# A change to a kernel

A Trainium2 kernel in raw Bass. Each change is traced through the code before it is run; then its result is given, and at the end why.

## The inputs

The reference program's inputs, by name, type and shape:

~~~text
x: float32 [8, 512, 32, 32]
L0_conv_in_w: float32 [512, 512]
L0_conv_in_b: float32 [512]
L0_conv_c1_w: float32 [256, 256]
L0_conv_c1_b: float32 [256]
L0_conv_c2_w: float32 [256, 256, 2, 2]
L0_conv_c2_b: float32 [256]
L0_conv_c3_w: float32 [256, 256, 2, 2]
L0_conv_c3_b: float32 [256]
L0_conv_out_w: float32 [512, 256]
L0_conv_out_b: float32 [512]
L0_conv_xw1: float32 [40, 256]
L0_conv_dtw1: float32 [256, 8]
L0_conv_dtb1: float32 [256]
L0_conv_Al1: float32 [256, 16]
L0_conv_Dv1: float32 [256]
L0_conv_g1: float32 [256]
L0_conv_be1: float32 [256]
L0_conv_xw2: float32 [40, 256]
L0_conv_dtw2: float32 [256, 8]
L0_conv_dtb2: float32 [256]
L0_conv_Al2: float32 [256, 16]
L0_conv_Dv2: float32 [256]
L0_conv_g2: float32 [256]
L0_conv_be2: float32 [256]
L0_conv_xw3: float32 [40, 256]
L0_conv_dtw3: float32 [256, 8]
L0_conv_dtb3: float32 [256]
L0_conv_Al3: float32 [256, 16]
L0_conv_Dv3: float32 [256]
L0_conv_g3: float32 [256]
L0_conv_be3: float32 [256]
L1_conv_qkv_w: float32 [1536, 512]
L1_conv_h_pos: float32 [32, 1, 512]
L1_conv_w_pos: float32 [1, 32, 512]
L2_conv_dw_w: float32 [512, 1, 3, 3]
L2_conv_dw_b: float32 [512]
L2_conv_ln_g: float32 [512]
L2_conv_ln_b: float32 [512]
L2_conv_off_w: float32 [512, 288]
L2_conv_off_b: float32 [288]
L2_conv_mask_w: float32 [512, 144]
L2_conv_mask_b: float32 [144]
L2_conv_in_w: float32 [512, 512]
L2_conv_in_b: float32 [512]
L2_conv_out_w: float32 [512, 512]
L2_conv_out_b: float32 [512]
~~~

## The kernel

This version passes the check below. Parts that the changes do not touch are left out, as marked.

~~~python
from contextlib import ExitStack
import numpy as np
import concourse.bass as bass
from concourse import mybir
ALU = mybir.AluOpType
ACT = mybir.ActivationFunctionType
AX = mybir.AxisListType
F32 = mybir.dt.float32
BF16 = mybir.dt.bfloat16
I32 = mybir.dt.int32
U32 = mybir.dt.uint32
FOREGROUND = [mybir.EngineType.PE, mybir.EngineType.Activation, mybir.EngineType.DVE, mybir.EngineType.SP]
P = 128
NB, C, H, W = 8, 512, 32, 32
N = H * W
CT = C // P
NH = N // 2
PT = N // P
# ... lines 19 to 25 left out
G, CG, KP = 16, C // 16, 9
# ... lines 27 to 29 left out
ITERS, EPS_T, EPS_D = 20, 1e-12, 1e-12
# ... lines 31 to 49 left out
class Order:
    def __init__(self, eng, sem):
        self.eng, self.sem, self.n = eng, sem, 0
    def mark(self, ins):
        ins.then_inc(self.sem, 1)
        self.n += 1
        return self.n
    def wait(self, n=None):
        self.eng.wait_ge(self.sem, self.n if n is None else n)
    def step(self, ins):
        self.mark(ins)
        self.wait()
class Gather:
    NG = 5
    def __init__(self, bd, image):
        self.bd, self.image, nc = bd, image, bd.nc
# ... lines 66 to 68 left out
        self.stored = self.sems[self.NG + 5:]
# ... lines 70 to 72 left out
        self.split = {}
    def plan(self, units, ticks=0, blocks=0):
        bd, nc, pool = self.bd, self.bd.nc, self.bd.nc.gpsimd
# ... lines 76 to 81 left out
        rows = [(n, k) for n in range(self.issued, min(self.units, self.target + self.NG - 1)) for k in range(KP)]
# ... lines 83 to 99 left out
        bd, nc = self.bd, self.bd.nc
# ... lines 101 to 111 left out
        bd, nc, n = self.bd, self.bd.nc, self.begun
        m, g = n // G, n % G
        gat = bd.gat[n % self.NG]
        blocks, turn = self.split.get(n, (0, 0))
# ... lines 116 to 128 left out
    def rest(self, dve):
        while self.begun < self.target:
            self.weigh(dve)
# ... lines 132 to 142 left out
    def close(self):
        nc = self.bd.nc
        nums = [s.num for s in self.sems]
        with nc.Block() as block:
            @block.gpsimd
            def _(pool):
                pool.dma_reset(range(min(nums), max(nums) + 1))
        self.bd.meet(self.sems)
# ... lines 151 to 167 left out
class Spread:
    def __init__(self, bd, dve, steps):
        self.bg, self.dve, self.steps, self.at = bd.bg, dve, steps, 0
        self.first = self.bg.begun if self.bg else 0
# ... lines 172 to 177 left out
    def end(self):
        if self.bg:
            self.bg.rest(self.dve)
class ScanPass:
# ... lines 182 to 198 left out
    def first(self, d):
        return slice(0, 1) if self.dirs[d] > 0 else slice(self.L - 1, self.L)
class Builder:
    def __init__(self, nc, io):
        self.nc, self.io = nc, io
        self.sems = []
        self.held = ExitStack()
        self.stage = 0
        names = [f"gathered{i}" for i in range(Gather.NG)] + ["gat_prod", "gat_summed", "gat_listed", "gat_granted", "gat_scaled", "dcn_stored0", "dcn_stored1"]
        self.gather_sems = [nc.alloc_semaphore(n) for n in names]
# ... lines 209 to 214 stand in the diff
        return s
    def zero_tables(self, sp):
        zero, wide = self.gat[0], KP * 4 * CG
        flat = self.io["tables"].rearrange("s r f -> (s r f)").rearrange("(p n) -> p n", p=P)
        full = flat.shape[1] // wide
        src = zero[:].rearrange("p (a f) -> p a f", a=1).to_broadcast([P, full, wide])
        sp.dma_start(flat[:, 0:full * wide].rearrange("p (a f) -> p a f", f=wide), src).then_inc(self.table_zero, 16)
        left = flat.shape[1] - full * wide
        if left:
            sp.dma_start(flat[:, full * wide:], zero[:, 0:left]).then_inc(self.table_zero, 16)
    def end_stage(self):
        self.meet(self.sems)
        self.held.close()
        self.sems = []
        self.stage += 1
    def meet(self, sems):
        nums = [s.num for s in sems]
        kept = self.gather_sems if sems is not self.gather_sems else []
# ... lines 233 to 235 left out
    def sb(self, ctx, name, shape, dt=F32):
        return ctx.enter_context(self.nc.sbuf_tensor(f"{name}_{self.stage}", shape, dt))
    def tick(self, eng):
        if self.bg:
            eng.sem_inc(self.bg.granted, 1)
    def scale(self, act, done, of):
        if self.bg:
            self.bg.scale(act, done, of)
    def background(self, block, units, first=None, then=None, ticks=0, blocks=0):
# ... lines 245 to 251 left out
        def _(sp):
            if first:
                first(sp)
            self.bg.keep(sp)
            if then:
                then(sp)
    def gather_only(self, units):
        with Stage(self.nc) as block:
            self.background(block, units)
            @block.vector
            def _(dve):
                self.bg.rest(dve)
# ... lines 264 to 267 left out
        nc, io = self.nc, self.io
        self.PS = ctx.enter_context(nc.psum_tensor("PS", [P, 8, 512], F32))
        self.cols = self.sb(ctx, "cols", [P, NCOL])
        self.ident = self.sb(ctx, "ident", [P, P])
        self.grp = self.sb(ctx, "grp", [P, P])
        self.ones = self.sb(ctx, "ones", [P, P])
# ... lines 274 to 277 left out
        self.eps = self.sb(ctx, "eps", [P, 2])
# ... lines 279 to 288 left out
        self.X = self.sb(ctx, "X", [P, CT, N])
        loaded, made = self.sem("const_loaded"), self.sem("const_made")
        vorder, a_made, a_signed = self.sem("const_order"), self.sem("A_made"), self.sem("A_signed")
        X, cols = self.X, self.cols
        with nc.Block() as block:
            @block.sync
            def _(sp):
                for dst, src in ((cols, io["cols"]), (self.ident, io["ident"]), (self.grp, io["grp"]),
                                 (self.basepos, io["basepos"]), (self.goff, io["goff"]),
                                 (self.sel, io["sel"])):
                    sp.dma_start(dst[:], src[:]).then_inc(loaded, 16)
                sp.dma_start(self.inb2[:], io["in_b2"][:]).then_inc(loaded, 16)
                sp.dma_start(self.omb[:, 0:NOFF], io["off_b"][:].to_broadcast([P, NOFF])).then_inc(loaded, 16)
                sp.dma_start(self.omb[:, NOFF:], io["mask_b"][:].to_broadcast([P, NMSK])).then_inc(loaded, 16)
                sp.wait_ge(made, 1)
# ... lines 304 to 316 left out
            def _(act):
                act.wait_ge(loaded, 16 * 9)
                for i in (1, 2, 3):
                    nc.scalar.activation(self.A[:, i - 1, :], self.col(f"Al{i}", 0, DT * NS), ACT.Exp)\
                        .then_inc(a_made, 1)
                act.wait_ge(a_made, 3)
            @block.gpsimd
            def _(pool):
                pool.wait_ge(a_made, 3)
                nc.gpsimd.tensor_scalar(self.A[:], self.A[:], -1.0, 1.0, ALU.mult, ALU.mult).then_inc(a_signed, 1)
                pool.wait_ge(a_signed, 1)
    def group_norm(self, ctx, tag, XN, sync=None, first=None):
        nc, X, PS = self.nc, self.X, self.PS
# ... lines 330 to 333 left out
        sc = self.sb(ctx, f"gn_sc{tag}", [P, 3, CT])
        stats, summed = self.sem(f"gn_stats{tag}"), self.sem(f"gn_summed{tag}")
        var_ready, sd_ready, order_s = self.sem(f"gn_var{tag}"), self.sem(f"gn_sd{tag}"), self.sem(f"gn_order{tag}")
        with Stage(nc) as block:
            self.background(block, self.share["norm" + tag], first=sync)
            @block.vector
            def _(dve):
                o = Order(dve, order_s)
                spread = Spread(self, dve, 2)
# ... lines 343 to 351 left out
                o.wait()
                o.mark(nc.vector.tensor_copy(ms[:, 0, :], mv[:, :, 0]))
                o.step(nc.vector.tensor_tensor(ms[:, 1, :], mv[:, :, 0], mv[:, :, 0], ALU.mult))
                nc.vector.tensor_tensor(ms[:, 1, :], ms[:, 1, :], mv[:, :, 1], ALU.add).then_inc(stats, 1)
# ... lines 356 to 359 left out
                nc.vector.tensor_tensor(sc[:, 1, :], gm[:, 1, :], sc[:, 0, :], ALU.subtract).then_inc(var_ready, 1)
# ... lines 361 to 367 left out
                o.wait()
            @block.tensor
            def _(pe):
                pe.wait_ge(stats, 1)
                nc.tensor.matmul(PS[:, 0, 0:2 * CT], self.grp[:], ms[:].rearrange("p a t -> p (a t)"),
                                 start=True, stop=True).then_inc(summed, 1)
            @block.scalar
            def _(act):
# ... lines 376 to 381 stand in the diff
            gate = self.sb(ctx, "gate", [P, DT, N])
            f = {i: self.sb(ctx, f"f{i}", [P, DT, LEN[i]]) for i in (1, 2, 3)}
            w_out = self.sb(ctx, "w_out", [P, DT, C])
# ... lines 385 to 391 stand in the diff
                p.f = f[p.fi]
                p.delta = self.sb(ctx, f"delta{p.tag}", [P, DT, p.L])
                p.dx = self.sb(ctx, f"dx{p.tag}", [P, DT, p.L])
                p.y = [p.dx, p.delta]
            with ExitStack() as c2:
                for p in passes:
                    p.xd = self.sb(c2, f"xd{p.tag}", [2 * BC, p.L])
                    p.bc = self.sb(c2, f"bc{p.tag}", [3 * BC, p.L], BF16)
# ... lines 400 to 406 stand in the diff
            gated, proj, added = self.sem("gated"), self.sem("l0_proj"), self.sem("l0_added")
            with Stage(nc) as block:
                self.background(block, self.share["out"])
                @block.vector
                def _(dve):
# ... lines 412 to 414 left out
                    spread = Spread(self, dve, 2 * CT)
                    for g in range(2 * CT):
                        dve.wait_ge(proj, g + 1)
                        x = X[:, g // 2, (g % 2) * NH:(g % 2 + 1) * NH]
                        nc.vector.scalar_tensor_tensor(out=x, in0=PS[:, g, :], scalar=self.col("out_b", g // 2),
                                                       in1=x, op0=ALU.add, op1=ALU.add).then_inc(added, 1)
# ... lines 421 to 423 left out
                def _(pe):
                    pe.wait_ge(gated, DT)
                    for g in range(2 * CT):
                        co, h = g // 2, g % 2
                        for k in range(DT):
                            mm = nc.tensor.matmul(PS[:, g, :], w_out[:, k, co * P:(co + 1) * P],
# ... lines 430 to 436 stand in the diff
        w_c2 = self.sb(ctx, "w_c2", [P, DT, 4, DI])
        w_c3 = self.sb(ctx, "w_c3", [P, DT, 4, DI])
        xin = self.sb(ctx, "xin", [P, DT, N])
        XN = self.sb(ctx, "XN0", [P, CT, N])
        x_loaded, win_loaded, w_loaded = self.sem("x_loaded"), self.sem("win_loaded"), self.sem("l0_w_loaded")
        conv_done, conv_out = self.sem("conv_done"), self.sem("conv_out")
        src = io["x"][bass.ds(b, 1)].rearrange("a (t p) f -> p (a t) f", p=P)
        def loads(sp):
            sp.dma_start(w_in[:], io["in_w"][:]).then_inc(win_loaded, 16)
            for dst, name in ((w_c1, "c1_w"), (w_c2, "c2_w"), (w_c3, "c3_w"),
                              (w_out, "out_w"), (xw, "xw"), (dtw, "dtw")):
                sp.dma_start(dst[:], io[name][:]).then_inc(w_loaded, 16)
        def first_loads(sp):
# ... lines 450 to 457 stand in the diff
        groups += [("c2", co, 0) for co in range(DT)] + [("c3", co, 0) for co in range(DT)]
        need = {"in": 0, "c1": 4, "c2": 12, "c3": 14}
        with Stage(nc) as block:
            self.background(block, self.share["conv"], ticks=16)
            @block.vector
            def _(dve):
                Spread(self, dve, 1).end()
            @block.tensor
            def _(pe):
                pe.wait_ge(win_loaded, 16)
                for n, (kind, co, h) in enumerate(groups):
                    if n == 8:
                        pe.wait_ge(w_loaded, 16 * 6)
                    if max(need[kind], n - 7) > 0:
                        pe.wait_ge(conv_out, max(need[kind], n - 7))
                    half = slice(h * NH, (h + 1) * NH)
                    cs = slice(co * P, (co + 1) * P)
# ... lines 475 to 491 left out
            def _(act):
                for n, (kind, co, h) in enumerate(groups):
                    act.wait_ge(conv_done, n + 1)
                    half = slice(h * NH, (h + 1) * NH)
                    if kind == "in" and co < DT:
                        dst, fn, bias = xin[:, co, half], ACT.Identity, self.col("in_b", co)
                    elif kind == "in":
                        dst, fn, bias = gate[:, co - DT, half], ACT.Silu, self.col("in_b", co)
                    elif kind == "c1":
                        dst, fn, bias = f[1][:, co, half], ACT.Identity, self.col("c1_b", co)
                    else:
                        i = 2 if kind == "c2" else 3
                        dst, fn, bias = f[i][:, co, :], ACT.Identity, self.col(f"{kind}_b", co)
# ... lines 505 to 517 stand in the diff
                    p = passes[i]
                    if i >= 2:
# ... lines 520 to 610 left out
        nc, PS = self.nc, self.PS
# ... lines 612 to 679 left out
                def weigh(k):
                    n, p, t, c = tiles[k]
                    dve.wait_ge(b_done, k + 1)
                    src = p.dx[:, t, :].rearrange("p (a s) -> p a s", a=1).to_broadcast([P, p.nn, p.L])
                    z = p.shaped(dB[k % 2])
                    nc.vector.tensor_tensor(z, z, src, ALU.mult).then_inc(weighed, 1)
# ... lines 686 to 724 left out
        nc, PS = self.nc, self.PS
# ... lines 726 to 728 left out
        mean_done, cent, sq_ready, var_done, ln_ready, rs_ready, fin, order_s = [self.sem(n) for n in names.split()]
# ... lines 730 to 826 left out
        nc, io, PS, X = self.nc, self.io, self.PS, self.X
# ... lines 828 to 846 left out
            def load(sp):
                sp.dma_start(wq[:], io["qkv_w"][:]).then_inc(w_loaded, 16)
# ... lines 849 to 1057 left out
    def l2_prepare_in(self, ctx, b):
        nc, io, PS, X = self.nc, self.io, self.PS, self.X
# ... lines 1060 to 1068 left out
        rs = self.sb(ctx, "rs", [P, N])
        XN = self.sb(ctx, "XN2", [P, CT, N])
        def load(sp):
            for dst, src in ((w_in[:], io["in_w2"]), (w_om[:, :, 0:NOFF], io["off_w"]),
                             (w_om[:, :, NOFF:], io["mask_w"])):
                sp.dma_start(dst, src[:]).then_inc(w_loaded, 16)
            sp.dma_start(io["keep"][bass.ds(b, 1)].rearrange("a p t f -> p (a t) f"), X[:]).then_inc(x_kept, 16)
# ... lines 1076 to 1080 left out
        stored = [self.sem(f"table_stored{i}") for i in range(4)]
# ... lines 1082 to 1090 left out
        with Stage(nc) as block:
# ... lines 1092 to 1167 left out
            def _(dve):
# ... lines 1169 to 1171 left out
                for pair in range(0, CT, 2):
                    before = o.n
                    for n, (dy, dx) in enumerate(taps):
                        for t in (pair, pair + 1):
# ... lines 1176 to 1187 left out
                            ins = nc.vector.scalar_tensor_tensor(out=out, in0=win, scalar=wk, in1=out,
# ... lines 1189 to 1255 left out
        self.bg = Gather(self, b)
# ... lines 1257 to 1262 left out
            def _(dve):
                o = Order(dve, wts_order)
                nc.vector.tensor_copy(idx[:], rowf.rearrange("p (m f) -> p m f", m=PT)).then_inc(self.bg.listed, 1)
                o.mark(nc.vector.tensor_tensor(wts[:, :, 1], e, wx, ALU.mult))
                o.step(nc.vector.tensor_tensor(wts[:, :, 3], low, wx, ALU.mult))
                o.mark(nc.vector.tensor_tensor(wts[:, :, 0], e, wts[:, :, 1], ALU.subtract))
                o.step(nc.vector.tensor_tensor(wts[:, :, 2], low, wts[:, :, 3], ALU.subtract))
                self.bg.rest(dve)
    def l2_output(self, b):
        nc, io, PS, X = self.nc, self.io, self.PS, self.X
        with ExitStack() as ctx:
# ... lines 1274 to 1278 left out
            with Stage(nc) as block:
# ... lines 1280 to 1287 left out
                def _(dve):
                    spread = Spread(self, dve, 1)
                    spread()
                    dve.wait_ge(x_back, 16)
                    for n in range(2 * CT):
                        dve.wait_ge(p_done, n + 1)
                        x = X[:, n // 2, (n % 2) * NH:(n % 2 + 1) * NH]
                        nc.vector.scalar_tensor_tensor(out=x, in0=PS[:, n, :], scalar=self.col("out_b2", n // 2),
                                                       in1=x, op0=ALU.add, op1=ALU.add).then_inc(p_added, 1)
# ... lines 1297 to 1299 left out
                def _(pe):
                    pe.wait_ge(d_loaded, 16)
# ... lines 1302 to 1315 left out
                def _(act):
                    for m in range(PT):
                        act.wait_ge(d_turned, m + 1)
                        nc.scalar.activation(dcnT[:, :, m * P:(m + 1) * P],
# ... lines 1320 to 1525 stand in the diff
    if bd.bg:
        bd.bg.image = b - 1
    bd.layer0(b, first=not bd.bg)
    bd.end_stage()
    bd.layer1()
# ... lines 1531 to 1565 stand in the diff
def _layout(i):
    a = {k: np.asarray(v) for k, v in i.items()}
    L0, L1, L2 = "L0_conv_", "L1_conv_", "L2_conv_"
    out = {"x": a["x"].reshape(NB, C, N)}
# ... lines 1570 to 1574 left out
    rows = np.r_[RDT:KX, 0:RDT]
    out["xw"] = np.ascontiguousarray(np.stack([_tiles(a[L0 + f"xw{k}"][rows].T, DT) for k in (1, 2, 3)], 1))
# ... lines 1577 to 1593 left out
    for name, (_, n) in COLS.items():
# ... lines 1595 to 1601 left out
    out = {"ident": np.eye(P, dtype=f), "sel": np.tile(np.eye(BC, dtype=f), (3, 1))}
# ... lines 1603 to 1612 left out
    out["dist"] = _tiles(np.exp(-d2.astype(f) / f(2.0 * FACTOR * N)).astype(f), PT)
    return out
def kernel(**inputs):
# ... lines 1616 to 1619 left out
    arrays, io = {}, {}
# ... lines 1621 to 1623 left out
        io[name] = nc.dram_tensor(f"in_{name}_dram", a.shape, _mybir.dt.from_np(a.dtype), kind="ExternalInput").ap()
    io["table"] = nc.dram_tensor("corner_table", (TW * TW * G, 4 * CG), _mybir.dt.float32, kind="Internal").ap()
    for name, shape in (("keep", (NB, P, CT, N)), ("dcn", (N, C))):
        io[name] = nc.dram_tensor(f"{name}_scratch", shape, _mybir.dt.float32, kind="Internal").ap()
# ... lines 1628 to 1631 left out
~~~

## The check

Each version is built for the chip and then run in the instruction-level simulator with its race detector on. The run must end, and the outputs must be finite and agree with the reference within bounds. A version can fail by a data race, a semaphore race, a deadlock, NaN or inf, wrong values, a read of memory that it has not written, or a refusal by the build. The simulator fills memory that was never written with NaN and refuses most reads of bytes that still belong to an earlier tile.

## Change 1, to the kernel above

~~~diff
--- before.py
+++ after.py
@@ -209,6 +209,7 @@
         self.bg = None
         self.share = WITHOUT
         self.table_zero = nc.alloc_semaphore("table_zero")
+        self.fetched = nc.alloc_semaphore("late_fetched")
     def sem(self, name):
         s = self.held.enter_context(self.nc.semaphore(f"{name}_{self.stage}"))
         self.sems.append(s)
@@ -376,6 +377,7 @@
                 act.wait_ge(var_ready, 1)
                 nc.scalar.activation(sc[:, 2, :], sc[:, 1, :], ACT.Sqrt, bias=self.eps[:, 0:1])\
                     .then_inc(sd_ready, 1)
+        return sc
     def layer0(self, b, first=False):
         nc, PS, X = self.nc, self.PS, self.X
         with ExitStack() as ctx:
@@ -385,7 +387,7 @@
             xw = self.sb(ctx, "xw", [P, 3, DT, KX])
             dtw = self.sb(ctx, "dtw", [RDT, 3, DI])
             with ExitStack() as c2:
-                self.l0_convs(c2, b, gate, f, w_out, xw, dtw, first)
+                self.l0_convs(c2, b, gate, f, w_out, xw, dtw)
             passes = [ScanPass("3", 3, 3, (1, -1)), ScanPass("2", 2, 2, (1, -1)),
                       ScanPass("1f", 1, 1, (1,)), ScanPass("1b", 1, 2, (-1,))]
             for p in passes:
@@ -400,7 +402,7 @@
                 dA = [self.sb(c2, f"dA{i}", [P, N]) for i in range(4)]
                 hs = [self.sb(c2, f"hs{i}", [P, N]) for i in range(2)]
                 hc = [self.sb(c2, f"hc{i}", [P, N]) for i in range(2)]
-                self.l0_steps(passes, xw, dtw, (hs, hc), (dA[0:2], dA[2:4]))
+                self.l0_steps(passes, xw, dtw, (hs, hc), (dA[0:2], dA[2:4]), self.zero_tables if first else None)
                 self.l0_recurrence(passes, dA, hs, hc)
             acc = {i: self.sb(ctx, f"acc{i}", [P, DT, LEN[i]]) for i in (1, 2, 3)}
             self.l0_norms(ctx, passes, acc)
@@ -430,7 +432,7 @@
                                                   acc[1][:, k, h * NH:(h + 1) * NH],
                                                   start=(k == 0), stop=(k == DT - 1))
                         mm.then_inc(proj, 1)
-    def l0_convs(self, ctx, b, gate, f, w_out, xw, dtw, first):
+    def l0_convs(self, ctx, b, gate, f, w_out, xw, dtw):
         nc, io, PS, X = self.nc, self.io, self.PS, self.X
         w_in = self.sb(ctx, "w_in", [P, CT, C])
         w_c1 = self.sb(ctx, "w_c1", [P, DT, DI])
@@ -450,8 +452,6 @@
             for t in range(CT):
                 sp.dma_start(X[:, t, :], src[:, t, :]).then_inc(x_loaded, 16)
             loads(sp)
-            if first:
-                self.zero_tables(sp)
         self.group_norm(ctx, "0", XN, sync=first_loads, first=lambda dve: dve.wait_ge(x_loaded, 16 * CT))
         groups = [("in", co, h) for co in range(CT) for h in range(2)]
         groups += [("c1", co, h) for co in range(DT) for h in range(2)]
@@ -505,13 +505,13 @@
                     nc.scalar.activation(dst, PS[:, n % 8, 0:dst.shape[-1]], fn, bias=bias).then_inc(conv_out, 1)
                     self.tick(act)
                 act.wait_ge(conv_out, len(groups))
-    def l0_steps(self, passes, xw, dtw, ebufs, rbufs):
+    def l0_steps(self, passes, xw, dtw, ebufs, rbufs, begin):
         nc, PS = self.nc, self.PS
         names = "xd_done xd_out lead_out left_out mid_out dt_done sp_in sp_out steps_order"
         xd_done, xd_out, lead_out, left_out, mid_out, dt_done, sp_in, sp_out, order_s = [self.sem(n) for n in names.split()]
         before = [sum(p.halves for p in passes[:i]) for i in range(len(passes) + 1)]
         with Stage(nc) as block:
-            self.background(block, self.share["steps"], blocks=12)
+            self.background(block, self.share["steps"], first=begin, blocks=12)
             @block.tensor
             def _(pe):
                 def rows(i):
@@ -1320,206 +1320,254 @@
                                              PS[:, m, :].rearrange("p (k f) -> p k f", k=CT), ACT.Copy)\
                             .then_inc(d_out, 1)
     def layer3(self, b):
-        nc, io, PS, X = self.nc, self.io, self.PS, self.X
+        with ExitStack() as ctx:
+            U, M, sc, rinv = self.l3_weights(ctx, b)
+            self.l3_power(ctx, b, U, M, sc, rinv, self.X)
+    def layer3_begin(self, b):
+        with ExitStack() as ctx:
+            self.l3_weights(ctx, b, keep=True)
+    def layer3_end(self, b, spare):
         with ExitStack() as ctx:
             U = self.sb(ctx, "U", [P, CT, N])
-            D = self.sb(ctx, "D", [P, PT, N])
-            M = self.sb(ctx, "M", [P, PT, N])
-            usq = [self.sb(ctx, f"usq{i}", [P, N]) for i in range(2)]
-            sqb = self.sb(ctx, "sqb", [P, N])
-            sqc = self.sb(ctx, "sqc", [P, PT])
-            fd = [self.sb(ctx, f"fd{i}", [P, N]) for i in range(2)]
-            cs = self.sb(ctx, "cs", [P, PT])
-            rinv = self.sb(ctx, "rinv", [P, PT])
-            wp = self.sb(ctx, "wp", [P, PT, 32])
-            row = self.sb(ctx, "row", [P, N])
-            raw = self.sb(ctx, "raw", [P, PT])
-            mw = self.sb(ctx, "mw", [P, PT])
-            tot = self.sb(ctx, "tot", [P, 2])
-            rs = self.sb(ctx, "rs3", [P, 3])
-            d_loaded = self.sem("d_loaded")
-            names = ("usq_ready sqb_done sqb_out sqc_done sqc_out gram_done gram_out fd_ready fd_root m_ready "
-                     "w_ready mv_done row0_out row1_out col_done raw_ready tot_done last_done prop_ready "
-                     "out_ready l3_order init3").split()
-            (usq_ready, sqb_done, sqb_out, sqc_done, sqc_out, gram_done, gram_out, fd_ready, fd_root, m_ready,
-             w_ready, mv_done, row0_out, row1_out, col_done, raw_ready, tot_done, last_done, prop_ready,
-             out_ready, order_s, init) = [self.sem(n) for n in names]
-            stored = self.sem("out_stored")
-            def load(sp):
-                sp.dma_start(D[:], io["dist"][:]).then_inc(d_loaded, 16)
-            def fill(dve):
-                nc.vector.memset(wp[:], 0.0).then_inc(init, 1)
-                dve.wait_ge(init, 1)
-            self.group_norm(ctx, "3", U, sync=load, first=fill)
-            with Stage(nc) as block:
-                self.background(block, self.share["gram"], blocks=12)
-                @block.scalar
-                def _(act):
+            M, X, sc, rinv = spare[b % 2]
+            self.l3_power(ctx, b, U, M, sc, rinv, X, spare)
+    def l3_fetch(self, sp, b, spare):
+        io = self.io
+        M, X, sc, rinv = spare[b % 2]
+        for dst, name in ((M, "weighted"), (sc, "scales"), (rinv, "inverses"), (X, "keep")):
+            sp.dma_start(dst[:], io[name][bass.ds(b, 1)].rearrange("a p t f -> p (a t) f") if name != "inverses" else
+                         io[name][bass.ds(b, 1)].rearrange("a p t -> p (a t)")).then_inc(self.fetched, 16)
+    def l3_weights(self, ctx, b, keep=False):
+        nc, io, PS, X = self.nc, self.io, self.PS, self.X
+        U = self.sb(ctx, "U", [P, CT, N])
+        D = self.sb(ctx, "D", [P, PT, N])
+        M = self.sb(ctx, "M", [P, PT, N])
+        usq = [self.sb(ctx, f"usq{i}", [P, N]) for i in range(2)]
+        sqb = self.sb(ctx, "sqb", [P, N])
+        sqc = self.sb(ctx, "sqc", [P, PT])
+        fd = [self.sb(ctx, f"fd{i}", [P, N]) for i in range(2)]
+        cs = self.sb(ctx, "cs", [P, PT])
+        rinv = self.sb(ctx, "rinv", [P, PT])
+        d_loaded = self.sem("d_loaded")
+        names = ("usq_ready sqb_done sqb_out sqc_done gram_done gram_out fd_ready fd_root m_ready "
+                 "rinv_ready half_kept l3_order").split()
+        (usq_ready, sqb_done, sqb_out, sqc_done, gram_done, gram_out, fd_ready, fd_root, m_ready,
+         rinv_ready, half_kept, order_s) = [self.sem(n) for n in names]
+        def load(sp):
+            sp.dma_start(D[:], io["dist"][:]).then_inc(d_loaded, 16)
+        sc = self.group_norm(ctx, "3", U, sync=load)
+        def store_half(sp):
+            sp.dma_start(io["keep"][bass.ds(b, 1)].rearrange("a p t f -> p (a t) f"), X[:]).then_inc(half_kept, 16)
+            sp.dma_start(io["scales"][bass.ds(b, 1)].rearrange("a p t f -> p (a t) f"), sc[:]).then_inc(half_kept, 16)
+            rows = io["weighted"][bass.ds(b, 1)].rearrange("a p t f -> p (a t) f")
+            for i in range(PT):
+                sp.wait_ge(m_ready, i + 1)
+                sp.dma_start(rows[:, i, :], M[:, i, :]).then_inc(half_kept, 16)
+            sp.wait_ge(rinv_ready, 1)
+            sp.dma_start(io["inverses"][bass.ds(b, 1)].rearrange("a p t -> p (a t)"), rinv[:]).then_inc(half_kept, 16)
+            sp.wait_ge(half_kept, 16 * (PT + 3))
+        with Stage(nc) as block:
+            self.background(block, self.share["gram"], first=store_half if keep else None, blocks=12)
+            @block.scalar
+            def _(act):
+                for t in range(CT):
+                    if t >= 2:
+                        act.wait_ge(sqb_done, t - 1)
+                    nc.scalar.activation(usq[t % 2][:], U[:, t, :], ACT.Square).then_inc(usq_ready, 1)
+                act.wait_ge(sqb_done, CT)
+                nc.scalar.activation(sqb[:].rearrange("p (h f) -> p h f", h=2), PS[:, 0:2, :], ACT.Copy)\
+                    .then_inc(sqb_out, 1)
+                for i in range(PT):
+                    act.wait_ge(fd_ready, i + 1)
+                    nc.scalar.activation(fd[i % 2][:], fd[i % 2][:], ACT.Sqrt, bias=self.eps[:, 1:2])\
+                        .then_inc(fd_root, 1)
+                    self.scale(act, i + 1, PT)
+            @block.tensor
+            def _(pe):
+                for t in range(CT):
+                    pe.wait_ge(usq_ready, t + 1)
+                    for h in range(2):
+                        mm = nc.tensor.matmul(PS[:, h, :], self.ones[:], usq[t % 2][:, h * NH:(h + 1) * NH],
+                                              start=(t == 0), stop=(t == CT - 1))
+                    mm.then_inc(sqb_done, 1)
+                pe.wait_ge(sqb_out, 1)
+                for i in range(PT):
+                    mm = nc.tensor.matmul(PS[:, 2, i:i + 1], sqb[0:1, i * P:(i + 1) * P], self.ones[0:1, 0:1],
+                                          start=True, stop=True)
+                mm.then_inc(sqc_done, 1)
+                for i in range(PT):
+                    if i >= 2:
+                        pe.wait_ge(gram_out, i - 1)
+                    for h in range(2):
+                        for k in range(CT):
+                            mm = nc.tensor.matmul(PS[:, 4 + 2 * (i % 2) + h, :], U[:, k, i * P:(i + 1) * P],
+                                                  U[:, k, h * NH:(h + 1) * NH],
+                                                  start=(k == 0), stop=(k == CT - 1))
+                    mm.then_inc(gram_done, 1)
+            @block.vector
+            def _(dve):
+                o = Order(dve, order_s)
+                spread = Spread(self, dve, PT)
+                dve.wait_ge(sqc_done, 1)
+                o.step(nc.vector.tensor_copy(sqc[:], PS[:, 2, 0:PT]))
+                dve.wait_ge(sqb_out, 1)
+                dve.wait_ge(d_loaded, 16)
+                def weigh(i):
+                    dve.wait_ge(fd_root, i + 1)
+                    nc.vector.tensor_tensor_reduce(M[:, i, :], fd[i % 2][:], D[:, i, :], 1.0, 0.0, ALU.mult,
+                                                   ALU.add, cs[:, i:i + 1]).then_inc(m_ready, 1)
+                for i in range(PT):
+                    dve.wait_ge(gram_done, i + 1)
+                    if i >= 2:
+                        dve.wait_ge(m_ready, i - 1)
+                    f2 = fd[i % 2][:].rearrange("p (h f) -> p h f", h=2)
+                    nc.vector.scalar_tensor_tensor(out=f2, in0=PS[:, 4 + 2 * (i % 2):6 + 2 * (i % 2), :],
+                                                   scalar=-2.0,
+                                                   in1=sqb[:].rearrange("p (h f) -> p h f", h=2),
+                                                   op0=ALU.mult, op1=ALU.add).then_inc(gram_out, 1)
+                    dve.wait_ge(gram_out, i + 1)
+                    nc.vector.tensor_scalar(fd[i % 2][:], fd[i % 2][:], sqc[:, i:i + 1], 0.0, ALU.add, ALU.max)\
+                        .then_inc(fd_ready, 1)
+                    if i:
+                        weigh(i - 1)
+                    spread()
+                weigh(PT - 1)
+                spread.end()
+                dve.wait_ge(m_ready, PT)
+                o.step(nc.vector.tensor_scalar(cs[:], cs[:], EPS_T, None, ALU.max))
+                nc.vector.reciprocal(rinv[:], cs[:]).then_inc(rinv_ready, 1)
+                dve.wait_ge(rinv_ready, 1)
+        return U, M, sc, rinv
+    def l3_power(self, ctx, b, U, M, sc, rinv, X, spare=None):
+        nc, io, PS = self.nc, self.io, self.PS
+        late = spare is not None
+        wp = self.sb(ctx, "wp", [P, PT, 32])
+        row = self.sb(ctx, "row", [P, N])
+        prop = self.sb(ctx, "prop", [P, N])
+        raw = self.sb(ctx, "raw", [P, PT])
+        mw = self.sb(ctx, "mw", [P, PT])
+        tot = self.sb(ctx, "tot", [P, 2])
+        rs = self.sb(ctx, "rs3", [P, 3])
+        names = ("w_ready mv_done row0_out row1_out col_done raw_ready tot_done last_done out_ready power_order "
+                 "first_w u_ready").split()
+        (w_ready, mv_done, row0_out, row1_out, col_done, raw_ready, tot_done, last_done, out_ready, order_s,
+         first_w, u_ready) = [self.sem(n) for n in names]
+        stored = self.sem("out_stored")
+        def prefetch(sp):
+            if b == 0:
+                self.l3_fetch(sp, b, spare)
+            if b + 1 < BATCHES - 1:
+                self.l3_fetch(sp, b + 1, spare)
+        with Stage(nc) as block:
+            self.background(block, self.share["power"], ticks=ITERS, blocks=10, first=prefetch if late else None,
+                            then=lambda sp: self.store(sp, b, X, out_ready, stored))
+            @block.tensor
+            def _(pe):
+                def total(k):
+                    pe.wait_ge(raw_ready, k + 1)
+                    nc.tensor.matmul(PS[:, 3, 0:PT], self.ones[:], raw[:], start=True, stop=True)\
+                        .then_inc(tot_done, 1)
+                for k in range(ITERS):
+                    if not k:
+                        pe.wait_ge(first_w, 2)
+                    else:
+                        pe.wait_ge(w_ready, k)
+                        pe.wait_ge(row0_out, k)
+                        pe.wait_ge(row1_out, k)
+                    for s in range(2):
+                        for h in range(2):
+                            for j in range(4):
+                                mm = nc.tensor.matmul(PS[32 * j:32 * j + 32, h, :], wp[:, 4 * s + j, :],
+                                                      M[:, 4 * s + j, h * NH:(h + 1) * NH],
+                                                      start=(s == 0), stop=(s == 1), skip_group_check=True)
+                    mm.then_inc(mv_done, 1)
+                    if k:
+                        total(k - 1)
+                    for i in range(PT):
+                        if i % (PT // 2) == 0:
+                            pe.wait_ge((row0_out, row1_out)[i // (PT // 2)], k + 1)
+                        mm = nc.tensor.transpose(PS[:, 4 + i // 4, (i % 4) * P:(i % 4 + 1) * P],
+                                                 row[:, i * P:(i + 1) * P], self.ident[:])
+                    mm.then_inc(col_done, 1)
+                total(ITERS - 1)
+                for h in range(2):
+                    mm = nc.tensor.matmul(PS[:, 6 + h, :], self.ones[:], row[:, h * NH:(h + 1) * NH],
+                                          start=True, stop=True)
+                mm.then_inc(last_done, 1)
+            @block.scalar
+            def _(act):
+                if late:
+                    act.wait_ge(self.fetched, 16 * 4 * (b + 1))
                     for t in range(CT):
-                        if t >= 2:
-                            act.wait_ge(sqb_done, t - 1)
-                        nc.scalar.activation(usq[t % 2][:], U[:, t, :], ACT.Square).then_inc(usq_ready, 1)
-                    act.wait_ge(sqb_done, CT)
-                    nc.scalar.activation(sqb[:].rearrange("p (h f) -> p h f", h=2), PS[:, 0:2, :], ACT.Copy)\
-                        .then_inc(sqb_out, 1)
-                    for i in range(PT):
-                        act.wait_ge(fd_ready, i + 1)
-                        nc.scalar.activation(fd[i % 2][:], fd[i % 2][:], ACT.Sqrt, bias=self.eps[:, 1:2])\
-                            .then_inc(fd_root, 1)
-                        self.scale(act, i + 1, PT)
-                @block.tensor
-                def _(pe):
-                    for t in range(CT):
-                        pe.wait_ge(usq_ready, t + 1)
-                        for h in range(2):
-                            mm = nc.tensor.matmul(PS[:, h, :], self.ones[:], usq[t % 2][:, h * NH:(h + 1) * NH],
-                                                  start=(t == 0), stop=(t == CT - 1))
-                        mm.then_inc(sqb_done, 1)
-                    pe.wait_ge(sqb_out, 1)
-                    for i in range(PT):
-                        mm = nc.tensor.matmul(PS[:, 2, i:i + 1], sqb[0:1, i * P:(i + 1) * P], self.ones[0:1, 0:1],
-                                              start=True, stop=True)
-                    mm.then_inc(sqc_done, 1)
-                    for i in range(PT):
-                        if i >= 2:
-                            pe.wait_ge(gram_out, i - 1)
-                        for h in range(2):
-                            for k in range(CT):
-                                mm = nc.tensor.matmul(PS[:, 4 + 2 * (i % 2) + h, :], U[:, k, i * P:(i + 1) * P],
-                                                      U[:, k, h * NH:(h + 1) * NH],
-                                                      start=(k == 0), stop=(k == CT - 1))
-                        mm.then_inc(gram_done, 1)
-                @block.vector
-                def _(dve):
-                    o = Order(dve, order_s)
-                    spread = Spread(self, dve, PT)
-                    dve.wait_ge(sqc_done, 1)
-                    o.step(nc.vector.tensor_copy(sqc[:], PS[:, 2, 0:PT]))
-                    dve.wait_ge(sqb_out, 1)
-                    dve.wait_ge(d_loaded, 16)
-                    def weigh(i):
-                        dve.wait_ge(fd_root, i + 1)
-                        nc.vector.tensor_tensor_reduce(M[:, i, :], fd[i % 2][:], D[:, i, :], 1.0, 0.0, ALU.mult,
-                                                       ALU.add, cs[:, i:i + 1]).then_inc(m_ready, 1)
-                    for i in range(PT):
-                        dve.wait_ge(gram_done, i + 1)
-                        if i >= 2:
-                            dve.wait_ge(m_ready, i - 1)
-                        f2 = fd[i % 2][:].rearrange("p (h f) -> p h f", h=2)
-                        nc.vector.scalar_tensor_tensor(out=f2, in0=PS[:, 4 + 2 * (i % 2):6 + 2 * (i % 2), :],
-                                                       scalar=-2.0,
-                                                       in1=sqb[:].rearrange("p (h f) -> p h f", h=2),
-                                                       op0=ALU.mult, op1=ALU.add).then_inc(gram_out, 1)
-                        dve.wait_ge(gram_out, i + 1)
-                        nc.vector.tensor_scalar(fd[i % 2][:], fd[i % 2][:], sqc[:, i:i + 1], 0.0, ALU.add, ALU.max)\
-                            .then_inc(fd_ready, 1)
-                        if i:
-                            weigh(i - 1)
-                        spread()
-                    weigh(PT - 1)
-                    spread.end()
-                    dve.wait_ge(m_ready, PT)
-                    o.step(nc.vector.tensor_scalar(cs[:], cs[:], EPS_T, None, ALU.max))
-                    o.step(nc.vector.reciprocal(rinv[:], cs[:]))
-                    o.step(nc.vector.tensor_scalar(wp[:, :, 0], rinv[:], 1.0 / N, None, ALU.mult))
-            with Stage(nc) as block:
-                self.background(block, self.share["power"], ticks=ITERS, blocks=10, then=lambda sp: self.store(sp, b, out_ready, stored))
-                @block.tensor
-                def _(pe):
-                    def total(k):
-                        pe.wait_ge(raw_ready, k + 1)
-                        nc.tensor.matmul(PS[:, 3, 0:PT], self.ones[:], raw[:], start=True, stop=True)\
-                            .then_inc(tot_done, 1)
-                    for k in range(ITERS):
-                        if k:
-                            pe.wait_ge(w_ready, k)
-                            pe.wait_ge(row0_out, k)
-                            pe.wait_ge(row1_out, k)
-                        for s in range(2):
-                            for h in range(2):
-                                for j in range(4):
-                                    mm = nc.tensor.matmul(PS[32 * j:32 * j + 32, h, :], wp[:, 4 * s + j, :],
-                                                          M[:, 4 * s + j, h * NH:(h + 1) * NH],
-                                                          start=(s == 0), stop=(s == 1), skip_group_check=True)
-                        mm.then_inc(mv_done, 1)
-                        if k:
-                            total(k - 1)
-                        for i in range(PT):
-                            if i % (PT // 2) == 0:
-                                pe.wait_ge((row0_out, row1_out)[i // (PT // 2)], k + 1)
-                            mm = nc.tensor.transpose(PS[:, 4 + i // 4, (i % 4) * P:(i % 4 + 1) * P],
-                                                     row[:, i * P:(i + 1) * P], self.ident[:])
-                        mm.then_inc(col_done, 1)
-                    total(ITERS - 1)
-                    for h in range(2):
-                        mm = nc.tensor.matmul(PS[:, 6 + h, :], self.ones[:], row[:, h * NH:(h + 1) * NH],
-                                              start=True, stop=True)
-                    mm.then_inc(last_done, 1)
-                @block.scalar
-                def _(act):
-                    for k in range(ITERS):
-                        act.wait_ge(mv_done, k + 1)
-                        if k:
-                            act.wait_ge(col_done, k)
-                        nc.scalar.activation(row[:, 0:NH], PS[:, 0, :], ACT.Copy).then_inc(row0_out, 1)
-                        self.tick(act)
-                        self.scale(act, k + 1, ITERS)
-                @block.vector
-                def _(dve):
-                    o = Order(dve, order_s)
-                    o.n = 4
-                    spread = Spread(self, dve, ITERS)
-                    def normal(k):
-                        dve.wait_ge(tot_done, k + 1)
-                        o.step(nc.vector.tensor_reduce(tot[:, 0:1], PS[:, 3, 0:PT], AX.X, ALU.add))
-                        o.step(nc.vector.tensor_scalar(tot[:, 1:2], tot[:, 0:1], EPS_T, None, ALU.max))
-                        o.step(nc.vector.reciprocal(rs[:, k % 2:k % 2 + 1], tot[:, 1:2]))
-                    for k in range(ITERS):
-                        dve.wait_ge(mv_done, k + 1)
-                        nc.vector.tensor_copy(row[:, NH:N], PS[:, 1, :]).then_inc(row1_out, 1)
-                        if k:
-                            normal(k - 1)
-                        dve.wait_ge(col_done, k + 1)
-                        o.step(nc.vector.tensor_reduce(
-                            mw[:], PS[:, 4:6, :].rearrange("p a (m j c) -> p (a m) j c", j=4, c=32)[:, :, :, 0],
-                            AX.X, ALU.add))
-                        if k:
-                            last = rs[:, (k - 1) % 2:(k - 1) % 2 + 1]
-                            nc.vector.scalar_tensor_tensor(out=wp[:, :, 0], in0=mw[:], scalar=last,
-                                                           in1=rinv[:], op0=ALU.mult, op1=ALU.mult)\
-                                .then_inc(w_ready, 1)
-                            nc.vector.tensor_scalar(raw[:], mw[:], last, None, ALU.mult)\
-                                .then_inc(raw_ready, 1)
-                        else:
-                            nc.vector.tensor_tensor(wp[:, :, 0], mw[:], rinv[:], ALU.mult).then_inc(w_ready, 1)
-                            nc.vector.tensor_copy(raw[:], mw[:]).then_inc(raw_ready, 1)
-                        spread()
-                    normal(ITERS - 1)
-                    spread.end()
-                    o.step(nc.vector.tensor_tensor(rs[:, 2:3], rs[:, 0:1], rs[:, 1:2], ALU.mult))
-                    dve.wait_ge(last_done, 1)
-                    prop = sqb[:]
-                    o.step(nc.vector.tensor_scalar(prop.rearrange("p (h f) -> p h f", h=2), PS[:, 6:8, :],
-                                                   rs[:, 2:3], None, ALU.mult))
-                    for t in range(CT):
-                        o.mark(nc.vector.tensor_tensor(U[:, t, :], U[:, t, :], prop, ALU.mult))
-                    for t in range(CT):
-                        o.wait(o.n - CT + 1 + t if t == 0 else o.n)
-                        nc.vector.tensor_tensor(X[:, t, :], X[:, t, :], U[:, t, :], ALU.add).then_inc(out_ready, 1)
-    def store(self, sp, b, ready, stored):
+                        nc.scalar.activation(U[:, t, :], X[:, t, :], ACT.Identity, scale=sc[:, 0, t:t + 1],
+                                             bias=sc[:, 1, t:t + 1]).then_inc(u_ready, 1)
+                for k in range(ITERS):
+                    act.wait_ge(mv_done, k + 1)
+                    if k:
+                        act.wait_ge(col_done, k)
+                    nc.scalar.activation(row[:, 0:NH], PS[:, 0, :], ACT.Copy).then_inc(row0_out, 1)
+                    self.tick(act)
+                    self.scale(act, k + 1, ITERS)
+            @block.vector
+            def _(dve):
+                o = Order(dve, order_s)
+                if late:
+                    dve.wait_ge(self.fetched, 16 * 4 * (b + 1))
+                nc.vector.memset(wp[:], 0.0).then_inc(first_w, 1)
+                dve.wait_ge(first_w, 1)
+                nc.vector.tensor_scalar(wp[:, :, 0], rinv[:], 1.0 / N, None, ALU.mult).then_inc(first_w, 1)
+                spread = Spread(self, dve, ITERS)
+                def normal(k):
+                    dve.wait_ge(tot_done, k + 1)
+                    o.step(nc.vector.tensor_reduce(tot[:, 0:1], PS[:, 3, 0:PT], AX.X, ALU.add))
+                    o.step(nc.vector.tensor_scalar(tot[:, 1:2], tot[:, 0:1], EPS_T, None, ALU.max))
+                    o.step(nc.vector.reciprocal(rs[:, k % 2:k % 2 + 1], tot[:, 1:2]))
+                for k in range(ITERS):
+                    dve.wait_ge(mv_done, k + 1)
+                    nc.vector.tensor_copy(row[:, NH:N], PS[:, 1, :]).then_inc(row1_out, 1)
+                    if k:
+                        normal(k - 1)
+                    dve.wait_ge(col_done, k + 1)
+                    o.step(nc.vector.tensor_reduce(
+                        mw[:], PS[:, 4:6, :].rearrange("p a (m j c) -> p (a m) j c", j=4, c=32)[:, :, :, 0],
+                        AX.X, ALU.add))
+                    if k:
+                        last = rs[:, (k - 1) % 2:(k - 1) % 2 + 1]
+                        nc.vector.scalar_tensor_tensor(out=wp[:, :, 0], in0=mw[:], scalar=last,
+                                                       in1=rinv[:], op0=ALU.mult, op1=ALU.mult)\
+                            .then_inc(w_ready, 1)
+                        nc.vector.tensor_scalar(raw[:], mw[:], last, None, ALU.mult)\
+                            .then_inc(raw_ready, 1)
+                    else:
+                        nc.vector.tensor_tensor(wp[:, :, 0], mw[:], rinv[:], ALU.mult).then_inc(w_ready, 1)
+                        nc.vector.tensor_copy(raw[:], mw[:]).then_inc(raw_ready, 1)
+                    spread()
+                normal(ITERS - 1)
+                spread.end()
+                o.step(nc.vector.tensor_tensor(rs[:, 2:3], rs[:, 0:1], rs[:, 1:2], ALU.mult))
+                dve.wait_ge(last_done, 1)
+                o.step(nc.vector.tensor_scalar(prop[:].rearrange("p (h f) -> p h f", h=2), PS[:, 6:8, :],
+                                               rs[:, 2:3], None, ALU.mult))
+                if late:
+                    dve.wait_ge(u_ready, CT)
+                for t in range(CT):
+                    o.mark(nc.vector.tensor_tensor(U[:, t, :], U[:, t, :], prop[:], ALU.mult))
+                for t in range(CT):
+                    o.wait(o.n - CT + 1 + t if t == 0 else o.n)
+                    nc.vector.tensor_tensor(X[:, t, :], X[:, t, :], U[:, t, :], ALU.add).then_inc(out_ready, 1)
+    def store(self, sp, b, X, ready, stored):
         dst = self.io["out"][bass.ds(b, 1)].rearrange("a (t p) f -> p (a t) f", p=P)
         for t in range(CT):
             if ready is not None:
                 sp.wait_ge(ready, t + 1)
-            sp.dma_start(dst[:, t, :], self.X[:, t, :]).then_inc(stored, 16)
+            sp.dma_start(dst[:, t, :], X[:, t, :]).then_inc(stored, 16)
         sp.wait_ge(stored, 16 * CT)
 WITHOUT = {"finish": 1, "norm0": 2, "conv": 6, "steps": 9, "scan": 46, "norms": 6, "out": 2, "norm1": 2, "attention": 34,
            "norm2": 1, "prepare": 18}
-BESIDE = {"finish": 1, "project": 3, "norm3": 1, "gram": 7, "power": 9, "norm0": 2, "conv": 5, "steps": 8, "scan": 42,
-          "norms": 5, "out": 2, "norm1": 1, "attention": 26, "norm2": 1, "prepare": 15}
-LAST = {"project": 3, "norm3": 1, "gram": 7, "power": 14}
+BESIDE = {"finish": 1, "project": 3, "norm3": 1, "gram": 7, "norm0": 2, "conv": 5, "steps": 8, "scan": 45,
+          "norms": 6, "out": 2, "norm1": 1, "attention": 30, "norm2": 1, "prepare": 16}
+LAST = {"power": 17, "project": 0, "norm3": 0, "gram": 0}
 BATCHES = NB
-LATE = 5
 SLOTS = 2
 def image(bd, b, share):
     bd.share = share
@@ -1531,35 +1579,46 @@
     bd.end_stage()
     bd.l2_prepare(b)
     bd.end_stage()
-def rest(bd, b, share):
-    bd.share = share
-    if b == BATCHES - 1:
-        bd.gather_only(PT * G)
-        bd.bg.close()
-        bd.bg = None
+def begin_rest(bd, b):
+    bd.share = BESIDE
+    bd.bg.image = b + 1
     bd.l2_output(b)
     bd.end_stage()
-    bd.layer3(b)
+    bd.layer3_begin(b)
     bd.end_stage()
 def program(nc, io):
     ctx = ExitStack()
     rows = TW * TW * G
-    io = dict(io, tables=nc.dram_tensor("corner_tables", (SLOTS, rows, 4 * CG), F32, kind="Internal").ap(),
-              sampled=nc.dram_tensor("sampled", (NB, N, C), F32, kind="Internal").ap())
+    internal = lambda name, shape: nc.dram_tensor(name, shape, F32, kind="Internal").ap()
+    io = dict(io, tables=internal("corner_tables", (SLOTS, rows, 4 * CG)), sampled=internal("sampled", (NB, N, C)),
+              weighted=internal("weighted", (NB, P, PT, N)), scales=internal("scales", (NB, P, 3, CT)),
+              inverses=internal("inverses", (NB, P, PT)))
     with ctx:
         bd = Builder(nc, io)
         bd.rows = io["tables"].rearrange("s r f -> (s r) f")
         bd.constants(ctx)
         bd.end_stage()
         image(bd, 0, WITHOUT)
-        with nc.Fori(1, LATE + 1) as b:
-            image(bd, b, WITHOUT)
-        for b in range(LATE + 1, BATCHES):
-            image(bd, b, WITHOUT if b == LATE + 1 else BESIDE)
-            bd.bg.image = b
-            rest(bd, b - LATE - 1, BESIDE)
-        for b in range(BATCHES - LATE - 1, BATCHES):
-            rest(bd, b, LAST)
+        image(bd, 1, WITHOUT)
+        begin_rest(bd, 0)
+        with nc.Fori(2, BATCHES) as b:
+            image(bd, b, BESIDE)
+            begin_rest(bd, b - 1)
+        bd.share = LAST
+        bd.bg.image = BATCHES - 1
+        with ExitStack() as late:
+            spare = [(bd.sb(late, f"late_M{i}", [P, PT, N]), bd.sb(late, f"late_X{i}", [P, CT, N]) if i else bd.X,
+                      bd.sb(late, f"late_sc{i}", [P, 3, CT]), bd.sb(late, f"late_rinv{i}", [P, PT])) for i in range(2)]
+            for b in range(BATCHES - 1):
+                bd.layer3_end(b, spare)
+                bd.end_stage()
+        bd.gather_only(PT * G)
+        bd.bg.close()
+        bd.bg = None
+        bd.l2_output(BATCHES - 1)
+        bd.end_stage()
+        bd.layer3(BATCHES - 1)
+        bd.end_stage()
 def _tiles(a, t):
     a = np.asarray(a)
     return np.ascontiguousarray(a.reshape(t, P, *a.shape[1:]).swapaxes(0, 1))
~~~

### Trace

1. The hunks in order.
- Builder gains semaphore `late_fetched` (`self.fetched`), outside `self.sems`.
- `group_norm` returns `sc`, [P, 3, CT].
- `layer0`, `l0_convs` and `l0_steps` move `zero_tables` from the SP queue of the norm0 stage to that of the steps stage.
- `layer3` becomes `l3_weights` plus `l3_power`. `layer3_begin` stores X, sc, M and rinv to DRAM `keep`, `scales`, `weighted`, `inverses` (`half_kept`). `layer3_end` runs power from `spare`.
- `l3_fetch` issues four DMAs into M, sc, rinv and X, each `.then_inc(self.fetched, 16)`.
- `l3_power` has `first_w`, `u_ready`, its own `prop` [P, N], and recomputes U on ScalarE when late.
- `store` takes X. The shares change, and `LATE` goes.
- `program`: images 0 and 1, `begin_rest(0)`, a loop over 2..7, seven `layer3_end` calls, then image 7's tail.

2. Does moving `zero_tables` break its source or its wait? In `layer0`, `bd.bg` is None only for image 0, so `first` holds there alone. The source `self.gat[0]` is untouched by a gather while `bg` is None. `table_zero` is allocated for the whole kernel, so the stage does not matter to its count. The steps stage still precedes `l2_prepare`. The line that waits for `table_zero` is left out, and the move stays before that point.

3. Gather shares. BESIDE without power: 1+3+1+7+2+5+8+45+6+2+1+30+1+16 = 128 = PT*G. Before the first looped image, the gather of image 1 has done finish 1, project 3, norm3 1, gram 7 = 12 units. At the end of each trip, the newest gather has done the same 12. Loop entry and back edge agree. For image 7, 12 units plus 7 * 17 = 119 gives 131, and `min(self.units, ...)` appears in the planning of rows; `gather_only(PT * G)` follows. WITHOUT is unchanged at 127, as before.

4. Can `store_half` deadlock? SP runs `first(sp)` before `self.bg.keep(sp)`, and `store_half` waits `m_ready` up to 8, which VectorE supplies between calls of `spread()`. VectorE would be stuck only if a weigh needed a store from this stage's `keep`. The gram share is 7 units against G = 16 per block of rows, so at most one block boundary falls inside. There are two stored semaphores, `dcn_stored0` and `dcn_stored1`, which suggests two alternating buffers; the one next needed was then completed at least 16 units back, in an earlier stage. The exact lines of `weigh` and `keep` are left out; nothing printed shows a cycle.

5. `store_half` reads: X is not written in the gram stage. `sc` is complete because the group norm stage has ended. M row i is read after `m_ready >= i+1`; `tensor_tensor_reduce` carries that increment. rinv is read after `rinv_ready`. The only wait on `half_kept` is for 16*(8+3) = 176, and the DMAs are 2+8+1 = 11. That is a total, met only when all have landed.
`keep[b]` is rewritten after `l2_output(b)` read it through `x_back`, a stage earlier.

6. New stage-local names in power. `first_w`: the memset gives 1, `dve.wait_ge(first_w, 1)`, the scale gives 2, and PE waits 2 for k = 0. At k = 1 PE waits `w_ready` 1, `row0_out` 1, `row1_out` 1. At k = 19 it waits 19 of each. `power_order` begins at 0 with `o.n = 0`, so the old `o.n = 4` is rightly gone. `prop` is written by a stepped instruction before its reads. PE reads late M only after `first_w` 2, which follows VectorE's fetched wait. U is written by ScalarE with `u_ready` 4 in total, and VectorE waits CT = 4. The ScalarE operands are SBUF with [P,1] scale and bias, legal. Whether `sc[:, 0]` and `sc[:, 1]` hold scale and bias at the end rests on left-out lines.

7. Space in the late phase, per partition: two M of 32 KiB = 64, late_X1 16, U 16, bd.X 16, row and prop 8, wp 1, and five gather buffers of 9*4*32*4 = 4608 bytes = 23 KiB. That is about 144 KiB plus constants, against about 208 usable. The last `layer3` grows by prop, 4 KiB.

8. Slots. b = 0 uses `spare[0]` (M0, bd.X), b = 1 `spare[1]`, b = 6 `spare[0]`. The fetch of b+1 writes the slot that b-1 used. Stage b-1 ended with `sp.wait_ge(stored, 16 * CT)` and the `end_stage` meet. At b = 0, bd.X is overwritten by the fetch of keep[0]; its last content, image 6, was stored and awaited in `store_half`. No overwrite of live data appears.

9. Is `fetched` unambiguous? Run stage b = 0. `prefetch` executes `if b == 0: self.l3_fetch(sp, 0, spare)`, four DMAs, and directly `self.l3_fetch(sp, 1, spare)`, four more. No wait stands between them. All eight add 16 to the same semaphore, up to 128. ScalarE and VectorE both do `wait_ge(self.fetched, 16 * 4 * (b + 1))`, that is 64.

10. Does anything make the first 64 belong to fetch 0? All eight are on SP. The Trainium skill (DMA: Bandwidth & Descriptors) says completion is not FIFO per issuing engine, and that with two DMAs in flight on one semaphore, the wait for the earlier can pass on increments from the later; it asks for one semaphore per in-flight slot. Fetch 0 issues M (4 MiB), sc, rinv, then X (2 MiB); fetch 1 issues M, sc, rinv, X. The two small DMAs of fetch 1, sc and rinv, may supply 32 while fetch 0's X or M is incomplete. So 64 can be reached by different sets of increments.

11. Consequence: with 64 met wrongly, ScalarE may read bd.X, or PE may read M0, under a DMA still writing. The root is the wait itself, met by increments of either fetch.

12. Middle trip, b = 1: fetch 2 is issued at stage start, and the wait is 128. Stage 0 has no wait on `fetched` for fetch 1's increments, and `fetched` is outside `self.sems`. Whether a left-out part of `meet` drains SP's DMAs is not shown. Last trip, b = 6: `b + 1 < 7` is false, nothing new is issued, and the wait is 448 = 7*64, a full total. Stage 0 fails without relying on any hidden line, since both fetches lie in one function.

13. Contrast: `x_loaded`, `w_loaded`, `half_kept` and `stored` are waited here only at their totals, and `win_loaded` is kept apart from `w_loaded`. Only `fetched` is waited midway while more increments are in flight.

14. Ranking. Deadlock at gram, space, and slot reuse closed on the available arithmetic. The `fetched` wait of 64 with 128 in flight is ambiguous however the stage is scheduled, and is met at the first `layer3_end`. The data race on X or M follows from it. The forecast is that the race detector reports a semaphore race at the wait on `late_fetched`.

Verdict before the run: it fails with a semaphore race (chance of passing: 10 in 100).

### Result

The version failed with a semaphore race.

~~~text
SemaphoreRace: DVE (I-31683) waits for semaphore $113 late_fetched >= 64, which can be met by SP (I-30772) (incremented it to 16), SP (I-30773) (incremented it to 32), SP (I-30774) (incremented it to 48), SP (I-30775) (incremented it to 64) and also by SP (I-30776) (incremented it to 80), SP (I-30777) (incremented it to 96), SP (I-30778) (incremented it to 112), SP (I-30779) (incremented it to 128): on hardware the wait may pass after either.
~~~

## Trying a fix

Steps 9, 10 and 12 found it: VectorE's wait for 64 on `late_fetched` counts fetch 0's increments (16 to 64), while fetch 1's (80 to 128) can meet it too. The identical ScalarE wait has the same fault. Each slot of `spare` needs its own count.

~~~diff
--- before.py
+++ after.py
@@ -210,5 +210,5 @@
         self.share = WITHOUT
         self.table_zero = nc.alloc_semaphore("table_zero")
-        self.fetched = nc.alloc_semaphore("late_fetched")
+        self.fetched = [nc.alloc_semaphore(f"late_fetched{i}") for i in range(2)]
     def sem(self, name):
         s = self.held.enter_context(self.nc.semaphore(f"{name}_{self.stage}"))
@@ -1337,5 +1337,5 @@
         for dst, name in ((M, "weighted"), (sc, "scales"), (rinv, "inverses"), (X, "keep")):
             sp.dma_start(dst[:], io[name][bass.ds(b, 1)].rearrange("a p t f -> p (a t) f") if name != "inverses" else
-                         io[name][bass.ds(b, 1)].rearrange("a p t -> p (a t)")).then_inc(self.fetched, 16)
+                         io[name][bass.ds(b, 1)].rearrange("a p t -> p (a t)")).then_inc(self.fetched[b % 2], 16)
     def l3_weights(self, ctx, b, keep=False):
         nc, io, PS, X = self.nc, self.io, self.PS, self.X
@@ -1498,5 +1498,5 @@
             def _(act):
                 if late:
-                    act.wait_ge(self.fetched, 16 * 4 * (b + 1))
+                    act.wait_ge(self.fetched[b % 2], 16 * 4 * (b // 2 + 1))
                     for t in range(CT):
                         nc.scalar.activation(U[:, t, :], X[:, t, :], ACT.Identity, scale=sc[:, 0, t:t + 1],
@@ -1513,5 +1513,5 @@
                 o = Order(dve, order_s)
                 if late:
-                    dve.wait_ge(self.fetched, 16 * 4 * (b + 1))
+                    dve.wait_ge(self.fetched[b % 2], 16 * 4 * (b // 2 + 1))
                 nc.vector.memset(wp[:], 0.0).then_inc(first_w, 1)
                 dve.wait_ge(first_w, 1)
~~~

Fetch b and fetch b+2 share a count, but SP issues the latter in stage b+1, after `store` in stage b waited for `out_ready`, which follows both engines' waits. Counts reach 256 for even and 192 for odd images. One more semaphore is the only new resource. The remaining risk is a fault in the late phase that the first error hid, likely in its interplay with left-out gather lines. Chance of passing: 80 in 100.

The patched version passed the check.

The pass confirms the cure and the counts of 256 and 192; the version was not run on a chip. The later slot's prefetch still overlaps the power loop, so nothing of the change is given up. The ScalarE wait was mended with VectorE's, and no run tested either hunk alone. The forecast's remaining risk rested on left-out gather lines and did not show.

## Why change 1 failed

The deciding rule is in the Trainium skill's page on DMA bandwidth and descriptors: DMAs of one issuing engine need not complete in order, so each in-flight slot needs its own semaphore. Before the change these lines needed no such count: M, `sc` and `rinv` stayed in SBUF within one `layer3`. A chip would be at risk too: the page reports stale reads from such sharing, so M, X, `sc` or `rinv` could be read before landing.

The trace in hindsight. The forecast of a semaphore race was right. Step 9 and the conclusion of step 10 decided it and hold. The example in step 10 is wrong in one point. Every fetch DMA spans 128 partitions and so runs on all 16 DMA engines, and by the same page an engine posts an increment only after all its earlier writes. All 32 increments of fetch 1's `sc` and `rinv` would therefore mean that fetch 0 had landed. The 64 is filled too early by engines that run ahead and post for fetch 1 while another engine still writes fetch 0. Recounted: the BESIDE shares sum to 128, `half_kept` gets 11 DMAs and 176, and the last shared wait was 7 * 64 = 448. At b = 1 the overlap does not recur: before it issues fetch 2, SP has waited in `store` for stores that it issued after fetch 1 and that run on all 16 engines, so by the same page fetch 1 has landed. The message shows the wait of stage b = 0. Steps 2, 4 and 6 rested partly on left-out lines (the `table_zero` wait, `weigh` and `keep`, the contents of `sc`). The patched version keeps those lines unchanged, so its pass settles them for the simulator, together with space and slot reuse.

To carry over. When a change adds a prefetch for the next slot, count every DMA increment that can be in flight on the semaphore at each wait. A target below that total races, even if all DMAs are issued from the same engine, unless the increments it does not count are ordered after the wait or after the increments it counts. One semaphore per slot removes the doubt, and so does a wait on the issuing engine for the earlier fetch before it issues the next.
